# A change to a kernel

A Trainium2 kernel in raw Bass. Each change is traced through the code before it is run; then its result is given, and at the end why.

## The inputs

From the reference program:

~~~python
kernel_name = 'mk_decoder_postln_d1_seqx_r2_0c94f0'
~~~

The reference program's inputs, by name, type and shape:

~~~text
x: float32 [8, 1024, 512]
ctx_2048: float32 [8, 64, 1024]
mask_BxS2_if0: int32 [8, 64]
L0_attn_proj_mat: float32 [32, 128]
L0_attn_Wq: float32 [512, 512]
L0_attn_bq: float32 [512]
L0_attn_Wk: float32 [512, 512]
L0_attn_bk: float32 [512]
L0_attn_Wv: float32 [512, 512]
L0_attn_bv: float32 [512]
L0_attn_Wo: float32 [512, 512]
L0_attn_bo: float32 [512]
L0_xattn_W_in: float32 [512, 512]
L0_xattn_b_in: float32 [512]
L0_xattn_g_res: float32 [512]
L0_xattn_g_init: float32 [1024]
L0_ffn_weight: float32 [512, 512]
L0_ffn_bias: float32 [512]
~~~

## The kernel

This version passes the check below. Parts that the changes do not touch are left out, as marked.

~~~python
from contextlib import ExitStack
import numpy as np
import concourse.bass as bass
from concourse import mybir
from concourse.alu_op_type import AluOpType as ALU
F32 = mybir.dt.float32
F32R = mybir.dt.float32r
BF16 = mybir.dt.bfloat16
I32 = mybir.dt.int32
ACT = mybir.ActivationFunctionType
AX_X = mybir.AxisListType.X
P = 128
BATCH, SEQ, D = 8, 1024, 512
HEADS, DH, MAP = 16, 32, 128
PATCHES, DCTX = 64, 1024
KD = D // P
CHUNK = 512
TPC = CHUNK // P
CHUNKS = SEQ // CHUNK
HPG = P // DH
GROUPS = HEADS // HPG
UNIT = 1024
KPAIRS = CHUNKS * GROUPS
PAIRS_A = 2 * KPAIRS
START = 11
HALVES = 2
TPH = TPC // HALVES
ROW = D + 1
# ... lines 29 to 34 left out
TURNS = 1.0 / (2 * np.pi * np.sqrt(DH))
BLOCK = 32
FP6_MAX = 7.5
SCALE_MIN = 1e-30
NBLK = D // BLOCK
FP6_ROUND = 1.5 * 2.0 ** 20
EXPONENT = 0x7F800000
# ... lines 42 to 52 stand in the diff
        if mode == "first":
            return self.first[step]
        if mode == "tail":
            return self.tail[step] - self.left
        return self.full[step] - self.left
    def of(self, mode, step, by):
        return self.place(mode, step, back=by in self.left_over and step not in self.left_over)
    def at(self, i, mode, step, back=0):
        return i * self.n + self.place(mode, step, back)
    def ring(self, mode, step, depth):
        assert self.n % depth == 0
        return self.place(mode, step) % depth
# ... lines 65 to 68 left out
def attention_steps():
    K = lambda c, g: ("k", c, g)
    Q = lambda c, g: ("q", c, g)
    V = lambda c, t: ("v", c, t)
    W = lambda c, t: ("wo", c, t)
    kv = lambda w: ("kv", w)
    out = lambda w: ("out", w)
    sin = lambda w: ("sin", w)
    cos = lambda w: ("cos", w)
    wf = lambda n: ("wf", n)
    save, turned = (lambda n: ("kvsave", n)), (lambda n: ("kvt", n))
    stats, norm = (lambda c: ("stats", c)), (lambda c, h: ("norm", c, h))
    after = {
        11: [sin(11), Q(1, 1), cos(11), norm(1, 0), norm(1, 1), V(0, 0), out(10)],
        12: [sin(12), Q(1, 2), cos(12), V(0, 1), out(11)],
        13: [sin(13), Q(1, 3), cos(13), W(0, 0), W(0, 1), out(12)],
        14: [sin(14), K(0, 0), cos(14), W(0, 2), W(0, 3), stats(0), out(13)],
        15: [sin(15), K(0, 1), cos(15), V(0, 2), norm(0, 0), out(14), norm(0, 1)],
# ... lines 87 to 98 left out
    steps = []
# ... lines 100 to 103 left out
    left = {x for x in steps[turn:] if x not in own} | {out(15), stats(1)} | {norm(1, h) for h in range(2)} | {W(1, t) for t in range(TPC)}
    steps = steps[turn:] + steps[:turn]
    after = {
        0: [V(0, 0), sin(0), K(0, 2), ("halves", "q"), cos(0), V(0, 1)],
        1: [sin(1), K(0, 3), cos(1), V(0, 2), V(0, 3), V(1, 0), kv(0)],
        2: [sin(2), K(1, 0), cos(2), V(1, 1), kv(1)],
    }
    first = [K(0, 0), ("halves", "v"), K(0, 1)]
    for w in range(3):
# ... lines 113 to 125 stand in the diff
def attention(nc, x, xT, WqT, bq, WkT, bk, WvT, bv, WoT, bo, proj, eye, lens, triangle, WinT, g_res, Wf,
# ... lines 127 to 134 stand in the diff
    gemm_of = lambda w: ("k" if w < KPAIRS else "q", (w % KPAIRS) // GROUPS, w % GROUPS)
    ctx = ExitStack()
    with ctx:
        sb = lambda name, shape, dt=F32: ctx.enter_context(nc.sbuf_tensor(name, shape, dt))
        ps = lambda name, shape: ctx.enter_context(nc.psum_tensor(name, shape, F32))
# ... lines 140 to 147 stand in the diff
        ident, ends = kept.ident, kept.ends
        half_power = sb("half_power", [P, 2, TPC])
        eps = sb("eps", [P, 2, TPC])
        zero = sb("zero", [P, 1])
        ones_row = sb("ones_row", [PATCHES, 1])
        xt_hi = [sb(f"xt_hi{c}", [P, KD, CHUNK], F32R) for c in range(CHUNKS)]
        xt_lo = [sb(f"xt_lo{c}", [P, KD, CHUNK], F32R) for c in range(CHUNKS)]
# ... lines 155 to 160 left out
        att_hi = sb("att_hi", [P, GROUPS, CHUNK], F32R)
        att_lo = sb("att_lo", [P, GROUPS, CHUNK], F32R)
        spare_hi, spare_lo = (kept.fold[:, n * CHUNK:(n + 1) * CHUNK].bitcast(F32R) for n in range(2))
        res = sb("res", [P, TPC, ROW])
        stats = sb("stats", [P, TPC, 6])
        moments = sb("moments", [P, TPC, 2])
        counted = sb("counted", [P, 1])
        ln = sb("ln", [P, 6, TPC])
        phases = ps("phases", [P, HPG, CHUNK])
        kv_sum = ps("kv_sum", [P, GROUPS, 2 * MAP])
        out_part = [kv_sum[:, 2 * r:2 * r + 2, :].rearrange("p g m -> p (g m)") for r in range(2)]
        bank = [ps(f"bank{r}", [P, D]) for r in range(2)]
        xt_loaded = sem("xt_loaded")
        x_loaded = [sem(f"x_loaded{h}") for h in range(HALVES)]
        stored = [sem("stored0"), kept.stored]
        split_hi, x_split = sem("split_hi"), sem("x_split")
        x_biased = sem("x_biased")
        out_done, out_free = sem("out_done"), sem("out_free")
        product_done, bank_free, hi_ready = sem("product_done"), sem("bank_free"), sem("hi_ready")
        phase_ready, rounded, frac_ready = sem("phase_ready"), sem("rounded"), sem("frac_ready")
        sin_done, fold_ready = sem("sin_done"), sem("fold_ready")
        feat_ready, feat_used = sem("feat_ready"), sem("feat_used")
        kv_saved = sem("kv_saved")
        summed, stats_done, moments_done = sem("summed"), sem("stats_done"), sem("moments_done")
# ... lines 185 to 191 stand in the diff
        x_part_in, k_part_in = [sem(f"x_part_in{n}") for n in range(KD)], [sem(f"k_part_in{n}") for n in range(KD)]
# ... lines 193 to 216 stand in the diff
        const_loads += [(kept.patch_of_row[h * PATCHES:(h + 1) * PATCHES, :], places[1:PATCHES + 1].rearrange("(p a) -> p a", a=1))
                        for h in range(P // PATCHES)]
        BIASES, CONSTS = 16 * len(bias_loads), 16 * len(const_loads)
        xT_v = xT.rearrange("(k p) (c t) -> c p k t", p=P, t=CHUNK)
        x_v = x.rearrange("(c l p) d -> c p l d", p=P, l=TPC)
        normed_v = normed.rearrange("(c l p) d -> c p l d", p=P, l=TPC)
        LAST = BATCH
        LN_STEPS = 8
# ... lines 225 to 237 stand in the diff
            def load_xt(k):
                sp.wait_ge(x_split, k)
                sp.dma_start(kept.xt_raw[:], xT_v[k]).then_inc(xt_loaded, 16)
            def load_x(k):
                if isinstance(k, int) and k == 0:
                    sp.wait_ge(w_split["o"], KD)
# ... lines 244 to 253 stand in the diff
                    for n in range(KD):
                        sp.dma_start(kept.xt_raw[:, n, :], xT_v[0][:, n, :]).then_inc(x_part_in[n], 16)
# ... lines 256 to 262 stand in the diff
                    load_x(0)
                    load_xt(2)
# ... lines 265 to 271 stand in the diff
                    sp.wait_ge(out_done, out_order.at(i, mode, ("out", PAIRS_A - 2)) + 1)
                    for r, rows in enumerate(kept.first_rows):
                        sp.dma_start(rows, normed.rearrange("(n l p) d -> n p l d", p=P, l=PAIR)[r]).then_inc(kept.x_loaded[r], 16)
# ... lines 275 to 291 stand in the diff
                load_x(2 * i)
                if mode != "last":
                    load_xt(2 * i + 3)
            batch(0, "first")
# ... lines 296 to 300 left out
        def _(pool):
# ... lines 302 to 313 left out
            def add_bias(k):
                if isinstance(k, int) and k == 0:
                    pool.wait_ge(const_in, CONSTS)
                for h in range(HALVES):
                    pool.wait_ge(x_loaded[h], 16 * (k + 1))
# ... lines 319 to 325 stand in the diff
                def step(n, instruction):
                    instruction.then_inc(ln_step, 1)
                    pool.wait_ge(ln_step, base + n)
                pool.wait_ge(moments_done, k + 1)
                step(1, pool.tensor_tensor(shifted, var, eps[:, 0, :], ALU.add))
                step(2, pool.tensor_tensor(rstd, shifted, half_power[:, 0, :], ALU.pow))
                step(3, pool.tensor_tensor(vr, var, rstd, ALU.mult))
                step(4, pool.tensor_tensor(square, vr, rstd, ALU.mult))
# ... lines 334 to 353 stand in the diff
                    split(1, 0, 0, mode)
# ... lines 355 to 372 stand in the diff
            batch(0, "first")
            with pool.Fori(1, LAST - 1) as i:
                batch(i, "loop")
            batch(LAST - 1, "last")
            batch(LAST, "tail")
        @block.tensor
        def _(pe):
            def product(out, left_hi, left_lo, right_hi, right_lo, in_parts=False):
                for n in range(KD):
                    if in_parts:
                        pe.wait_ge(x_split if n == KD - 1 else x_part_lo, 1 if n == KD - 1 else n + 1)
                        pe.wait_ge(w_split["k"], n + 1)
                    pe.matmul(out, left_hi(n), right_hi(n), start=(n == 0), stop=False)
                    pe.matmul(out, left_hi(n), right_lo(n), start=False, stop=False)
                    last = pe.matmul(out, left_lo(n), right_hi(n), start=False, stop=(n == KD - 1))
                return last
            def key_phases(hi, lo):
                for t in range(TPC):
                    tok = slice(t * P, t * P + P)
# ... lines 392 to 404 stand in the diff
                    wait(pe, bank_free, i * order.n + max(places) + 1)
                for s in steps_of(mode):
# ... lines 407 to 482 left out
                    elif kind == "wo":
                        _, c, t = s
                        freed(n - 2)
                        pe.wait_ge(out_free, i * out_order.n + out_order.of(mode, ("out", KPAIRS + GROUPS * c + GROUPS - 1), s) + 1)
                        rows = slice(t * P, t * P + P)
                        product(b[:], lambda m: att_parts(c, m)[0][:, rows], lambda m: att_parts(c, m)[1][:, rows],
                                lambda m: whi["o"][:, m, :], lambda m: wlo["o"][:, m, :]).then_inc(product_done, 1)
                    elif kind == "ends":
                        pe.wait_ge(lens_ready, 1)
                        pe.wait_ge(out_free, out_order.at(i, mode, ("out", PAIRS_A - 1)) + 1)
                        pe.matmul(kv_sum[0:PATCHES, 0, 0:BATCH], triangle_sb[:], lens_f[:], start=True, stop=True).then_inc(ends_summed, 1)
# ... lines 494 to 506 stand in the diff
            batch(LAST, "tail")
        @block.scalar
        def _(act):
            def batch(i, mode):
                for s in steps_of(mode):
# ... lines 512 to 546 left out
                    elif kind in ("k", "q"):
# ... lines 548 to 550 left out
                        act.wait_ge(product_done, order.at(i, mode, s) + 1)
                        wait(act, phase_ready, PAIRS_A * batch_of(i, s) + w - 1)
                        act.activation(stack_hi[w % 2][:], b[:], ACT.Identity, bias=bias[kind][:, g:g + 1]).then_inc(hi_ready, 1)
                    elif kind == "out":
# ... lines 555 to 568 stand in the diff
                act.wait_ge(x_part_in[n], 16)
                act.activation(xt_hi[0][:, n, :], kept.xt_raw[:, n, :], ACT.Identity).then_inc(x_part_hi, 1)
                act.wait_ge(k_part_in[n], 16)
                act.activation(whi["k"][:, n, :], stage["k"][:, n, :], ACT.Identity).then_inc(w_hi_done["k"], 1)
# ... lines 573 to 580 left out
        def _(dve):
            def low_parts(m):
                for n in range(KD):
                    if m == "k":
                        dve.wait_ge(x_part_hi, n + 1)
                        last = dve.tensor_tensor(xt_lo[0][:, n, :], kept.xt_raw[:, n, :], xt_hi[0][:, n, :].bitcast(F32), ALU.subtract)
# ... lines 587 to 617 stand in the diff
                        dve.wait_ge(w_in["o"], 16)
                        dve.tensor_copy(whi["o"][:], stage["o"]).then_inc(w_hi_done["o"], 1)
                        dve.wait_ge(w_hi_done["o"], 1)
# ... lines 621 to 626 stand in the diff
                        b = bank[order.ring(mode, s, 2)]
                    if kind == "phase":
# ... lines 629 to 657 left out
                    elif kind == "kvt":
                        dve.wait_ge(product_done, n + 1)
                        dve.tensor_copy(kv_cols[:, :, 2 * s[1] * P:2 * (s[1] + 1) * P],
                                        b[:].rearrange("p (f n) -> p f n", f=2)).then_inc(bank_free, 1)
                    elif kind == "out":
                        w = s[1]
                        g = w % GROUPS
                        dve.wait_ge(hi_ready, hi_order.at(i, mode, s) + 1)
                        hi, lo = att_parts(w // GROUPS - CHUNKS, g)
                        dve.tensor_tensor(lo, out_part[w % len(out_part)], hi.bitcast(F32), ALU.subtract).then_inc(out_free, 1)
                    elif kind == "wo":
                        _, c, t = s
# ... lines 670 to 679 stand in the diff
                        dve.tensor_scalar(counted[:], stats[:, 0, 0:1], 1.0, None, ALU.mult)
                        for t in range(TPC):
                            last = dve.bn_aggr(moments[:, t, :], stats[:, t, :])
                        last.then_inc(moments_done, 1)
# ... lines 684 to 706 stand in the diff
                        dve.wait_ge(ends_step, 2)
                        dve.tensor_tensor(ends[:], ends[:], wrapped[:], ALU.add).then_inc(ends_step, 1)
                        dve.wait_ge(ends_step, 3)
                        dve.tensor_copy(all_ones[:], ones_row[:].to_broadcast([PATCHES, PATCHES])).then_inc(ends_step, 1)
                        dve.tensor_tensor(spread, ident[0:PATCHES, 0:PATCHES].unsqueeze(1).to_broadcast([PATCHES, BATCH, PATCHES]),
                                          ends[:].unsqueeze(2).to_broadcast([PATCHES, BATCH, PATCHES]), ALU.mult).then_inc(ends_step, 1)
                    elif kind == "repeats":
# ... lines 714 to 725 left out
                        dve.scalar_tensor_tensor(ends[:], repeats[:], NEVER, ends[:], ALU.mult, ALU.max)
            dve.memset(half_power[:, 0, :], -0.5)
            dve.memset(half_power[:, 1, :], 0.5)
# ... lines 729 to 747 stand in the diff
PAIRS = BATCH * SEQ // (PAIR * P)
PPB = SEQ // (PAIR * P)
BODY_BATCHES = 2
# ... lines 751 to 753 left out
RING = BODY
# ... lines 755 to 788 left out
    steps = [(what, of(what), *tile) for what, *tile in slot_order(mode, s)]
    return [x for x in steps if mode != "last" or x[0] not in OF_BATCH or x[1] < BODY]
def context_and_quantised(nc, normed, ctx_in, bf, kept, out):
    slots = {mode: [slot_steps(mode, s) for s in range(FFN if mode == "tail" else BODY)] for mode in ("first", "loop", "last", "tail")}
    GEMM = ("lin", "turn", "ffn", "back")
    every = {mode: [x for slot in slots[mode] for x in slot] for mode in slots}
    left = {x for x in every["loop"] if x[1] < 0}
    def order_of(*kinds):
        return Order([x for x in every["loop"] if x[0] in kinds], left, every["tail"], every["first"])
    GEMM = ("lin", "turn", "ffn", "back")
    order = order_of(*GEMM)
    hi_order = order_of("turn", "back")
    ctx = ExitStack()
    with ctx:
        sb = lambda name, shape, dt=F32: ctx.enter_context(nc.sbuf_tensor(name, shape, dt))
        ps = lambda name, shape: ctx.enter_context(nc.psum_tensor(name, shape, F32))
        sem = lambda name: ctx.enter_context(nc.semaphore(name))
        win_hi, win_lo, wf_hi, wf_lo, ident, ends = kept.win_hi, kept.win_lo, kept.wf_hi, kept.wf_lo, kept.ident, kept.ends
# ... lines 807 to 815 left out
        bank = [ps(f"bank2_{r}", [P, D]) for r in range(4)]
# ... lines 817 to 826 left out
        scaled = [sb(f"scaled{r}", [P, PAIR * D]) for r in range(2)]
        grid = sb("grid", [P, PAIR * D])
        quantised = sb("quantised", [P, PAIR * D])
        scale = [sb(f"scale{r}", [P, PAIR * NBLK]) for r in range(2)]
# ... lines 831 to 846 left out
        stored = [sem(f"stored2_{r}") for r in range(RING)]
        product_done, bank_free, hi_ready = sem("product2_done"), sem("bank2_free"), sem("hi2_ready")
# ... lines 849 to 855 left out
        normed_v = normed.rearrange("(n l p) d -> n p l d", p=P, l=PAIR)
# ... lines 857 to 875 left out
        def _(sp):
            def body(i, mode):
                for s, _ in slots_of(mode):
# ... lines 879 to 882 left out
                    if s in CONTEXT_LOADS[mode]:
                        b = BODY_BATCHES * i + s // PPB + 1
                        sp.wait_ge(patch_ready, b)
# ... lines 886 to 892 stand in the diff
        @block.gpsimd
        def _(pool):
            wide = lambda a: a[:].unsqueeze(2).to_broadcast([P, PAIR * NBLK, BLOCK])
            blocks = lambda a: a[:].rearrange("p (b j) -> p b j", j=BLOCK)
            def body(i, mode):
                for s, steps in slots_of(mode):
                    for step in steps:
# ... lines 900 to 906 left out
                        elif kind == "scale" and runs(mode, step):
# ... lines 908 to 910 left out
                            for t in TILES:
                                rows = scaled[k % 2][:, t * D:(t + 1) * D].rearrange("p (b j) -> p b j", j=BLOCK)
# ... lines 913 to 943 left out
            def product(o, hi, lo, w_hi, w_lo, closed):
                for n in range(KD):
                    cols = slice(n * P, n * P + P)
                    pe.matmul(o, hi[:, cols], w_hi[:, n, :], start=(n == 0), stop=False)
                    pe.matmul(o, hi[:, cols], w_lo[:, n, :], start=False, stop=False)
                    last = pe.matmul(o, lo[:, cols], w_hi[:, n, :], start=False, stop=(closed and n == KD - 1))
                return last
            def body(i, mode):
                def freed(*places):
                    wait(pe, bank_free, i * order.n + max(places) + 1)
# ... lines 954 to 1002 left out
            def store(i, k):
                pair = BODY * i + k
                act.wait_ge(normed3, PAIR * (pair + 1))
                act.dma_start(out_v[pair], xs[k % RING][:, :, 0:D]).then_inc(stored[k % RING], 16)
# ... lines 1007 to 1148 left out
    def __init__(self, nc, ctx):
        sb = lambda name, shape, dt=F32: ctx.enter_context(nc.sbuf_tensor(name, shape, dt))
        self.win_hi, self.win_lo = sb("win_hi", [P, KD, D], F32R), sb("win_lo", [P, KD, D], F32R)
        self.wf_hi, self.wf_lo = sb("wf_hi", [P, KD, D], F32R), sb("wf_lo", [P, KD, D], F32R)
        self.xt_raw = sb("xt_raw", [P, KD, CHUNK])
        self.kv_cols = sb("kv_cols", [P, 2, D])
        self.feat = [sb(f"feat{r}", [P, 2, UNIT]) for r in range(2)]
        self.fold = sb("fold", [P, UNIT])
        self.first_rows = [f[:].rearrange("p a n -> p (a n)")[:, 0:PAIR * ROW].rearrange("p (l n) -> p l n", l=PAIR) for f in self.feat]
        self.x_loaded = [ctx.enter_context(nc.semaphore(f"x2_loaded{r}")) for r in range(RING)]
        self.context_in = ctx.enter_context(nc.semaphore("context_in"))
        self.decay = sb("decay_sb", [PATCHES, P])
        self.patch_of_row = sb("patch_of_row", [P, 1])
        self.stored = ctx.enter_context(nc.semaphore("stored"))
        self.kv_rows = sb("kv_rows", [P, GROUPS, 2 * MAP])
        self.ident = sb("ident", [P, P])
        self.ends = sb("ends", [PATCHES, BATCH])
def program(nc, t, out):
    normed = nc.dram_tensor("normed", (BATCH * SEQ, ROW), F32, kind="Internal").ap()
    with ExitStack() as ctx:
        kept = Kept(nc, ctx)
# ... lines 1170 to 1182 left out
~~~

## The check

Each version is built for the chip and then run in the instruction-level simulator with its race detector on. The run must end, and the outputs must be finite and agree with the reference within bounds. A version can fail by a data race, a semaphore race, a deadlock, NaN or inf, wrong values, a read of memory that it has not written, or a refusal by the build. The simulator fills memory that was never written with NaN and refuses most reads of bytes that still belong to an earlier tile.

## Change 1, to the kernel above

~~~diff
--- before.py
+++ after.py
@@ -42,11 +42,11 @@
 MAGNITUDE = 0x7FFFFFFF
 NEVER = 2.0 ** 20
 class Order:
-    def __init__(self, steps, left, tail=None, first=None):
+    def __init__(self, steps, left, tail=None, first=None, added=()):
         self.full = {s: n for n, s in enumerate(steps)}
         self.first = {s: n for n, s in enumerate(s for s in first or steps if s not in left and s in self.full)}
-        self.tail = {s: n for n, s in enumerate(s for s in tail or steps if s in left and s in self.full)}
-        self.n, self.left, self.left_over = len(steps), len(self.tail), left
+        self.tail = {s: n for n, s in enumerate(s for s in tail or steps if (s in left and s in self.full) or s in added)}
+        self.n, self.left, self.left_over = len(steps), len(self.tail) - len(added), left
     def place(self, mode, step, back=0):
         if back:
             return self.first[step] - self.n
@@ -113,13 +113,13 @@
         first += [("phase", w)] + after[w]
     first += [x for x in steps[steps.index(("phase", 3)):] if x not in left]
     after = {
-        12: [sin(12), Q(1, 2), wf(0), cos(12), wf(1), out(11)],
-        13: [sin(13), Q(1, 3), cos(13), wf(2), W(0, 0), W(0, 1), out(12)],
-        14: [sin(14), cos(14), W(0, 2), W(0, 3), stats(0), out(13)],
-        15: [sin(15), cos(15), wf(3), out(14), wf(4), norm(0, 0), norm(0, 1), out(15), wf(5), W(1, 0), W(1, 1), ("ends",), W(1, 2), ("repeats",), W(1, 3),
-             stats(1), norm(1, 0), norm(1, 1)],
+        12: [sin(12), Q(1, 2), cos(12), out(11)],
+        13: [sin(13), Q(1, 3), cos(13), W(0, 0), out(12)],
+        14: [sin(14), cos(14), W(0, 1), W(0, 2), wf(0), out(13)],
+        15: [sin(15), cos(15), W(0, 3), stats(0), wf(1), out(14), wf(2), out(15), wf(3), norm(0, 0), norm(0, 1), ("ends",), W(1, 0),
+             ("repeats",), W(1, 1), W(1, 2), W(1, 3), stats(1), norm(1, 0), norm(1, 1)],
     }
-    tail = [("win",), out(10)]
+    tail = [out(10)]
     for w in range(START + 1, PAIRS_A):
         tail += [("phase", w)] + after[w]
     return steps, left, tail, first
@@ -127,8 +127,8 @@
               b_in, g_init, decay, places, ctx_in, kept, normed):
     steps, left, tail, first = attention_steps()
     assert {s for s in steps if s not in left} == {s for s in first if s[0] != "halves"}
-    GEMM = ("k", "q", "v", "wo", "kvt")
-    order_of = lambda *kinds: Order([s for s in steps if s[0] in kinds], left, tail, first)
+    GEMM = ("k", "q", "v", "wo", "kvt", "wf")
+    order_of = lambda *kinds: Order([s for s in steps if s[0] in kinds], left, tail, first, [s for s in tail if s[0] in kinds and s[0] == "wf"])
     order = order_of(*GEMM)
     out_order = order_of("out")
     hi_order = order_of("k", "q", "out")
@@ -140,8 +140,8 @@
         sem = lambda name: ctx.enter_context(nc.semaphore(name))
         whi = {"k": kept.win_hi, "v": kept.wf_hi, "q": sb("wq_hi", [P, KD, D], F32R), "o": sb("wo_hi", [P, KD, D], F32R)}
         wlo = {"k": kept.win_lo, "v": kept.wf_lo, "q": sb("wq_lo", [P, KD, D], F32R), "o": sb("wo_lo", [P, KD, D], F32R)}
-        proj_hi = sb("proj_hi", [P, 2, MAP], F32R)
-        proj_lo = sb("proj_lo", [P, 2, MAP], F32R)
+        proj_hi = sb("proj_hi", [P, MAP], F32R)
+        proj_lo = sb("proj_lo", [P, MAP], F32R)
         bias = {"k": sb("bk_col", [P, GROUPS]), "q": sb("bq_col", [P, GROUPS])}
         bv_all = sb("bv_all", [P, D])
         bo_all = sb("bo_all", [P, D])
@@ -185,7 +185,8 @@
         ln_step, normed_ready = sem("ln_step"), sem("normed_ready")
         in_rows = lambda a: a[:].rearrange("p a b -> p (a b)").rearrange("p (k o) -> p k o", k=KD)
         stage = {"v": in_rows(feat[3]), "k": in_rows(feat[1]), "q": in_rows(feat[2]), "o": res[:, :, 0:D]}
-        pstage = sb("proj_stage", [P, 2, MAP])
+        scratch = sb("scratch", [P, 2, D])
+        pstage = scratch[:, 0, 0:MAP]
         w_in = {m: sem(f"w{m}_in") for m in "vkqo"}
         bias_in, const_in, zeroed, proj_in, scaled = sem("bias_in"), sem("const_in"), sem("zeroed"), sem("proj_in"), sem("scaled")
         w_hi_done = {m: sem(f"w{m}_hi_done") for m in "vkqo"}
@@ -193,24 +194,25 @@
         x_part_hi, x_part_lo = sem("x_part_hi"), sem("x_part_lo")
         w_split = {m: sem(f"w{m}_split") for m in "vkqo"}
         proj_hi_done, proj_split = sem("proj_hi_done"), sem("proj_split")
-        wf_grid, wround, wq, win_stage = kept.xt_raw, v[0][:], v[1][:], v[0]
-        wf_bank = [phases[:, m, :] for m in range(KD)]
+        wf_grid, wround, wq, win_stage, x_last = kept.xt_raw, scratch[:, 0, :], scratch[:, 1, :], v[0], v[1]
         g_res_col = sb("g_res_col", [P, KD])
         all_ones = sb("all_ones", [PATCHES, PATCHES])
         repeats = sb("repeats", [PATCHES, BATCH])
-        spread = v[0][0:PATCHES, 0, :].rearrange("p (b q) -> p b q", b=BATCH)
-        equal = v[0][0:PATCHES, 1, :].rearrange("p (b q) -> p b q", b=BATCH)
+        spread = scratch[0:PATCHES, 0, :].rearrange("p (b q) -> p b q", b=BATCH)
+        equal = scratch[0:PATCHES, 1, :].rearrange("p (b q) -> p b q", b=BATCH)
         ends_rows = kv_sum[0:PATCHES, 2:4, :].rearrange("p g m -> p (g m)")
         lens_i, lens_f, wrapped = sb("lens_i", [PATCHES, BATCH], I32), sb("lens_f", [PATCHES, BATCH]), sb("wrapped", [PATCHES, BATCH])
         triangle_sb = sb("triangle_sb", [PATCHES, PATCHES])
         constants_in = sem("constants_in")
-        win_in, win_hi_done, win_split = sem("win_in"), sem("win_hi_done"), sem("win_split")
-        wf_turned, wf_hi_done, wf_split = sem("wf_turned"), sem("wf_hi_done"), sem("wf_split")
+        win_in, win_scaled, win_hi_done, win_split = sem("win_in"), sem("win_scaled"), sem("win_hi_done"), sem("win_split")
+        x_last_in, wf_hi_done = sem("x_last_in"), sem("wf_hi_done")
         lens_ready, ends_summed, ends_spread, ends_step = sem("lens_ready"), sem("ends_summed"), sem("ends_spread"), sem("ends_step")
         wf_in, wf_step, wf_moved = sem("wf_in"), sem("wf_step"), sem("wf_moved")
         wscale, winv = sb("wscale", [P, KD, NBLK]), sb("winv", [P, KD, NBLK])
         in_blocks = lambda a: a[:].rearrange("p k (b j) -> p k b j", j=BLOCK)
-        per_block = lambda a: a[:].unsqueeze(3).to_broadcast([P, KD, NBLK, BLOCK])
+        row_blocks = lambda a: a.rearrange("p (b j) -> p b j", j=BLOCK)
+        per_block = lambda a, n: a[:, n, :].unsqueeze(2).to_broadcast([P, NBLK, BLOCK])
+        PEAKS, ROUNDED, MOVED = 3, lambda n: 5 + 4 * n, lambda n: KD + 5 * n
         bias_loads = [(bv_all[:], bv.rearrange("(a n) -> a n", a=1).to_broadcast([P, D])), (bias["k"][:], bk), (bias["q"][:], bq)]
         const_loads = [(ident[:], eye), (bo_all[:], bo.rearrange("(a n) -> a n", a=1).to_broadcast([P, D])),
                        (g_res_col[:], g_res), (lens_i[:], lens), (triangle_sb[:], triangle), (kept.decay[:], decay)]
@@ -225,13 +227,13 @@
         in_half = lambda h: slice(h * TPH, h * TPH + TPH)
         first_uses = {mode: [next(s for s in order if s[0] in ("k", "v") and s[1] == c) for c in range(CHUNKS)]
                       for mode, order in (("first", first), ("loop", steps))}
-        first_uses["tail"] = []
+        first_uses["tail"], first_uses["last"] = [], first_uses["loop"]
         def att_parts(c, g):
             return (spare_hi, spare_lo) if c == 1 and g == 0 else (att_hi[:, g, :], att_lo[:, g, :])
         def batch_of(i, step):
             return i - 1 if step in left else i
         def steps_of(mode):
-            return {"tail": tail, "first": first, "loop": steps}[mode]
+            return {"tail": tail, "first": first, "loop": steps, "last": steps}[mode]
         block = ctx.enter_context(nc.Block())
         @block.sync
         def _(sp):
@@ -244,10 +246,10 @@
                 for h in range(HALVES):
                     wait(sp, stored[h], 16 * k)
                     sp.dma_start(res[:, in_half(h), 0:D], x_v[k][:, in_half(h), :]).then_inc(x_loaded[h], 16)
-            def store(k):
+            def store(k, last=False):
                 for h in range(HALVES):
                     sp.wait_ge(normed_ready, HALVES * k + h + 1)
-                    sp.dma_start(normed_v[k][:, in_half(h), :], res[:, in_half(h), :]).then_inc(stored[h], 16)
+                    sp.dma_start(normed_v[k][:, in_half(h), :], res[:, in_half(h), :]).then_inc(kept.stored if last else stored[h], 16)
             def batch(i, mode):
                 if mode == "first":
                     wk_v = WkT.rearrange("(k p) o -> p k o", p=P)
@@ -256,7 +258,7 @@
                         sp.dma_start(stage["k"][:, n, :], wk_v[:, n, :]).then_inc(k_part_in[n], 16)
                     sp.wait_ge(zeroed, 1)
                     for r in range(HPG):
-                        sp.dma_start(pstage[DH * r:DH * r + DH, r % 2, :], proj).then_inc(proj_in, 16)
+                        sp.dma_start(scratch[DH * r:DH * r + DH, 0, 0:MAP], proj).then_inc(proj_in, 16)
                     for m, w in (("v", WvT), ("q", WqT), ("o", WoT)):
                         sp.dma_start(stage[m], w.rearrange("(k p) o -> p k o", p=P)).then_inc(w_in[m], 16)
                     load_xt(1)
@@ -265,7 +267,8 @@
                     load_xt(3)
                     return
                 store(2 * i - 2)
-                load_x(2 * i - 1)
+                if mode != "tail":
+                    load_x(2 * i - 1)
                 if mode == "tail":
                     sp.dma_start(kv_rows[0:PATCHES, :, :].rearrange("p g m -> p (g m)"),
                                  places.rearrange("(a n) -> a n", a=1).to_broadcast([PATCHES, SEQ])).then_inc(constants_in, 16)
@@ -275,17 +278,19 @@
                     sp.wait_ge(out_done, out_order.at(i, mode, ("out", PAIRS_A - 1)) + 1)
                     sp.dma_start(kv_cols[:, 0, :], b_in.rearrange("(a n) -> a n", a=1).to_broadcast([P, D])).then_inc(constants_in, 16)
                     sp.dma_start(kv_cols[0:PATCHES, 1, :], g_init.rearrange("(a n) -> a n", a=1)[:, 0:D].to_broadcast([PATCHES, D])).then_inc(constants_in, 16)
-                    sp.wait_ge(wf_turned, KD)
+                    sp.wait_ge(product_done, order.at(i, mode, ("wf", KD - 1)) + 1)
                     sp.dma_start(kept.xt_raw[0:PATCHES, 0:2, :].rearrange("p a n -> p (a n)"), ctx_in[0]).then_inc(kept.context_in, 16)
                     sp.wait_ge(constants_in, 16 * 3)
-                    store(2 * i - 1)
-                    sp.wait_ge(stored[0], 16 * CHUNKS * LAST)
+                    store(2 * i - 1, last=True)
+                    sp.wait_ge(stored[0], 16 * (CHUNKS * LAST - 1))
                     return
                 if mode == "last":
                     sp.wait_ge(x_split, 2 * LAST)
                     sp.dma_start(wf_grid[:], Wf.rearrange("(k p) i -> p k i", p=P)).then_inc(wf_in, 16)
                     sp.wait_ge(feat_used, KPAIRS * i + GROUPS)
                     sp.dma_start(win_stage[:], WinT.rearrange("(k p) o -> p k o", p=P)).then_inc(win_in, 16)
+                    sp.wait_ge(feat_used, KPAIRS * (i + 1))
+                    sp.dma_start(x_last[:], x_v[2 * i + 1]).then_inc(x_last_in, 16)
                 else:
                     load_xt(2 * i + 2)
                 store(2 * i - 1)
@@ -319,7 +324,7 @@
                     for t in range(h * TPH, h * TPH + TPH):
                         last = pool.tensor_tensor(res[:, t, 0:D], res[:, t, 0:D], bo_all[:], ALU.add)
                     last.then_inc(x_biased, 1)
-            def powers(k):
+            def powers(k, last=False):
                 var = moments[:, :, 1]
                 shifted, rstd, vr, square, inv, scale = (ln[:, n, :] for n in range(6))
                 base = k * LN_STEPS
@@ -334,20 +339,45 @@
                 step(5, pool.tensor_tensor(shifted, square, eps[:, 1, :], ALU.add))
                 step(6, pool.tensor_tensor(inv, shifted, half_power[:, 0, :], ALU.pow))
                 step(7, pool.tensor_tensor(scale, rstd, inv, ALU.mult))
+                if last:
+                    for h in range(HALVES):
+                        pool.wait_ge(stored[h], 16 * k)
                 pool.tensor_tensor(res[:, :, RMS_COL:RMS_COL + 1].rearrange("p t o -> p (t o)"), shifted,
                                    half_power[:, 1, :], ALU.pow).then_inc(ln_step, 1)
-            def round_weight():
-                pool.wait_ge(wf_step, 6)
-                pool.tensor_tensor(wq, wf_grid[:], wround, ALU.add).then_inc(wf_moved, 1)
-                pool.wait_ge(wf_moved, 1)
-                pool.tensor_tensor(wq, wq, wround, ALU.subtract).then_inc(wf_moved, 1)
-                pool.wait_ge(wf_moved, 2)
-                pool.tensor_tensor(wf_grid[:], wq, wf_grid[:], ALU.subtract).then_inc(wf_moved, 1)
-            def dequantise_weight():
-                pool.wait_ge(wf_step, 8)
-                pool.tensor_tensor(wq, wq, wf_grid[:], ALU.subtract).then_inc(wf_moved, 1)
-                pool.wait_ge(wf_moved, 4)
-                pool.tensor_tensor(in_blocks(wf_grid), in_blocks(wq), per_block(wscale), ALU.mult).then_inc(wf_moved, 1)
+            def add_last_bias():
+                pool.wait_ge(x_last_in, 16)
+                for h in range(HALVES):
+                    for t in range(h * TPH, h * TPH + TPH):
+                        last = pool.tensor_tensor(x_last[:, t, :], x_last[:, t, :], bo_all[:], ALU.add)
+                    last.then_inc(x_biased, 1)
+            def quantise_weight():
+                pool.wait_ge(wf_step, PEAKS)
+                for n in range(KD):
+                    pool.tensor_tensor(row_blocks(wf_grid[:, n, :]), row_blocks(wf_grid[:, n, :]), per_block(winv, n), ALU.mult).then_inc(wf_moved, 1)
+                for n in range(KD):
+                    pool.wait_ge(wf_step, ROUNDED(n))
+                    pool.wait_ge(wf_moved, MOVED(n))
+                    pool.tensor_tensor(wq, wf_grid[:, n, :], wround, ALU.add).then_inc(wf_moved, 1)
+                    pool.wait_ge(wf_moved, MOVED(n) + 1)
+                    pool.tensor_tensor(wq, wq, wround, ALU.subtract).then_inc(wf_moved, 1)
+                    pool.wait_ge(wf_moved, MOVED(n) + 2)
+                    pool.tensor_tensor(wf_grid[:, n, :], wq, wf_grid[:, n, :], ALU.subtract).then_inc(wf_moved, 1)
+                    pool.wait_ge(wf_step, ROUNDED(n) + 2)
+                    pool.tensor_tensor(wq, wq, wf_grid[:, n, :], ALU.subtract).then_inc(wf_moved, 1)
+                    pool.wait_ge(wf_moved, MOVED(n) + 4)
+                    pool.tensor_tensor(row_blocks(wf_grid[:, n, :]), row_blocks(wq), per_block(wscale, n), ALU.mult).then_inc(wf_moved, 1)
+                pool.wait_ge(wf_moved, MOVED(KD))
+            def residual_weight(i):
+                pool.wait_ge(win_in, 16)
+                pool.wait_ge(product_done, order.at(i, "last", ("k", CHUNKS - 1, GROUPS - 1)) + 1)
+                for n in range(KD):
+                    pool.tensor_tensor(win_stage[:, n, :], win_stage[:, n, :], g_res_col[:, n:n + 1].to_broadcast([P, D]), ALU.mult).then_inc(win_scaled, 1)
+                for n in range(KD):
+                    pool.wait_ge(win_scaled, n + 1)
+                    pool.tensor_tensor(whi["k"][:, n, :], win_stage[:, n, :], zero[:].to_broadcast([P, D]), ALU.add).then_inc(win_hi_done, 1)
+                for n in range(KD):
+                    pool.wait_ge(win_hi_done, n + 1)
+                    pool.tensor_tensor(wlo["k"][:, n, :], win_stage[:, n, :], whi["k"][:, n, :].bitcast(F32), ALU.subtract).then_inc(win_split, 1)
             def batch(i, mode):
                 if mode == "first":
                     split(0, 1, 0, mode)
@@ -355,18 +385,18 @@
                     add_bias(0)
                     return
                 if mode == "tail":
-                    round_weight()
+                    add_last_bias()
+                    residual_weight(i - 1)
                     powers(2 * i - 2)
-                    dequantise_weight()
-                    add_bias(2 * i - 1)
-                    powers(2 * i - 1)
-                    pool.wait_ge(wf_moved, 5)
+                    powers(2 * i - 1, last=True)
                     return
                 split(i, 1, i, mode)
                 powers(2 * i - 2)
                 add_bias(2 * i - 1)
                 if mode != "last":
                     split(i + 1, 0, i, mode)
+                else:
+                    quantise_weight()
                 powers(2 * i - 1)
                 add_bias(2 * i)
             pool.wait_ge(zeroed, 1)
@@ -392,13 +422,13 @@
                     for n, (st, pr) in enumerate(((hi, proj_hi), (lo, proj_hi), (hi, proj_lo))):
                         for h in range(HPG):
                             rows = slice(DH * h, DH * h + DH)
-                            last = pe.matmul(phases[:, h, tok], st[rows, tok], pr[rows, h % 2, :], start=(n == 0), stop=(n == 2))
+                            last = pe.matmul(phases[:, h, tok], st[rows, tok], pr[rows, :], start=(n == 0), stop=(n == 2))
                 return last
             def query_phases(hi, lo):
                 for n, (st, pr) in enumerate(((hi, proj_hi), (lo, proj_hi), (hi, proj_lo))):
                     for h in range(HPG):
                         rows = slice(DH * h, DH * h + DH)
-                        last = pe.matmul(phases[:, h, :], pr[rows, h % 2, :], st[rows, :], start=(n == 0), stop=(n == 2))
+                        last = pe.matmul(phases[:, h, :], pr[rows, :], st[rows, :], start=(n == 0), stop=(n == 2))
                 return last
             def batch(i, mode):
                 def freed(*places):
@@ -494,13 +524,13 @@
                     elif kind == "repeats":
                         pe.wait_ge(ends_step, 5)
                         pe.matmul(ends_rows, all_ones[:], spread.rearrange("p b q -> p (b q)"), start=True, stop=True).then_inc(ends_spread, 1)
-                    elif kind == "wf" and s[1] == 5:
-                        pe.wait_ge(wf_moved, 5)
-                        pe.wait_ge(frac_ready, 2 * PAIRS_A * LAST)
-                        for m in range(KD):
-                            for o in range(KD):
-                                last = pe.transpose(wf_bank[m][:, o * P:(o + 1) * P], wf_grid[:, o, m * P:(m + 1) * P], ident[:])
-                            last.then_inc(wf_turned, 1)
+                    elif kind == "wf":
+                        m = s[1]
+                        pe.wait_ge(wf_moved, MOVED(KD))
+                        freed(n - 2)
+                        for o in range(KD):
+                            last = pe.transpose(b[:, o * P:(o + 1) * P], wf_grid[:, o, m * P:(m + 1) * P], ident[:])
+                        last.then_inc(product_done, 1)
             batch(0, "first")
             with pe.Fori(1, LAST) as i:
                 batch(i, "loop")
@@ -555,14 +585,10 @@
                         w = s[1]
                         act.wait_ge(out_done, out_order.at(i, mode, s) + 1)
                         act.activation(att_parts(w // GROUPS - CHUNKS, w % GROUPS)[0], out_part[w % len(out_part)], ACT.Identity).then_inc(hi_ready, 1)
-                    elif kind == "win":
-                        act.wait_ge(win_in, 16)
-                        for m in range(KD):
-                            act.activation(whi["k"][:, m, :], win_stage[:, m, :], ACT.Identity, scale=g_res_col[:, m:m + 1]).then_inc(win_hi_done, 1)
-                    elif kind == "wf" and s[1] == 5:
-                        for m in range(KD):
-                            act.wait_ge(wf_turned, m + 1)
-                            act.activation(whi["v"][:, m, :], wf_bank[m], ACT.Identity).then_inc(wf_hi_done, 1)
+                    elif kind == "wf":
+                        m = s[1]
+                        act.wait_ge(product_done, order.at(i, mode, s) + 1)
+                        act.activation(whi["v"][:, m, :], bank[order.ring(mode, s, 2)][:], ACT.Identity).then_inc(wf_hi_done, 1)
             for to, of in bias_loads:
                 act.dma_start(to, of).then_inc(bias_in, 16)
             for n in range(KD):
@@ -587,31 +613,24 @@
                         last.then_inc(x_split if n == KD - 1 else x_part_lo, 1)
                     dve.wait_ge(w_hi_done[m], n + 1)
                     dve.tensor_tensor(wlo[m][:, n, :], stage[m][:, n, :], whi[m][:, n, :].bitcast(F32), ALU.subtract).then_inc(w_split[m], 1)
-            def quantise_weight(n):
-                if n == 0:
-                    dve.wait_ge(const_in, CONSTS)
-                    dve.tensor_copy(lens_f[:], lens_i[:]).then_inc(lens_ready, 1)
-                    dve.wait_ge(wf_in, 16)
-                    dve.tensor_reduce(wscale[:], in_blocks(wf_grid), AX_X, ALU.max, apply_absolute_value=True).then_inc(wf_step, 1)
-                    dve.wait_ge(wf_step, 1)
-                    dve.tensor_scalar(wscale[:], wscale[:], 1.0 / FP6_MAX, SCALE_MIN, ALU.mult, ALU.max).then_inc(wf_step, 1)
-                    dve.wait_ge(wf_step, 2)
-                    dve.reciprocal(winv[:], wscale[:]).then_inc(wf_step, 1)
-                elif n == 1:
-                    dve.wait_ge(wf_step, 3)
-                    dve.tensor_tensor(in_blocks(wf_grid), in_blocks(wf_grid), per_block(winv), ALU.mult).then_inc(wf_step, 1)
-                elif n == 2:
-                    dve.wait_ge(wf_step, 4)
-                    dve.wait_ge(feat_used, KPAIRS * BATCH)
-                    dve.tensor_scalar(wround.bitcast(I32), wf_grid[:].bitcast(I32), EXPONENT, None, ALU.bitwise_and).then_inc(wf_step, 1)
-                    dve.wait_ge(wf_step, 5)
-                    dve.tensor_scalar(wround, wround, 1.0, FP6_ROUND, ALU.max, ALU.mult).then_inc(wf_step, 1)
-                elif n == 3:
-                    dve.wait_ge(wf_moved, 3)
-                    dve.scalar_tensor_tensor(wf_grid[:], wround, 2.0 ** -4 / FP6_ROUND, wf_grid[:], ALU.mult, ALU.is_equal).then_inc(wf_step, 1)
-                elif n == 4:
-                    dve.wait_ge(wf_step, 7)
-                    dve.scalar_tensor_tensor(wf_grid[:], wround, 2.0 ** -3 / FP6_ROUND, wf_grid[:], ALU.mult, ALU.mult).then_inc(wf_step, 1)
+            def weight_peaks():
+                dve.wait_ge(wf_in, 16)
+                dve.tensor_reduce(wscale[:], in_blocks(wf_grid), AX_X, ALU.max, apply_absolute_value=True).then_inc(wf_step, 1)
+                dve.wait_ge(wf_step, 1)
+                dve.tensor_scalar(wscale[:], wscale[:], 1.0 / FP6_MAX, SCALE_MIN, ALU.mult, ALU.max).then_inc(wf_step, 1)
+                dve.wait_ge(wf_step, 2)
+                dve.reciprocal(winv[:], wscale[:]).then_inc(wf_step, 1)
+            def weight_steps(n):
+                dve.wait_ge(wf_moved, n + 1)
+                dve.wait_ge(wf_step, ROUNDED(n) - 2)
+                dve.tensor_scalar(wround.bitcast(I32), wf_grid[:, n, :].bitcast(I32), EXPONENT, None, ALU.bitwise_and).then_inc(wf_step, 1)
+                dve.wait_ge(wf_step, ROUNDED(n) - 1)
+                dve.tensor_scalar(wround, wround, 1.0, FP6_ROUND, ALU.max, ALU.mult).then_inc(wf_step, 1)
+            def weight_ties(n):
+                dve.wait_ge(wf_moved, MOVED(n) + 3)
+                dve.scalar_tensor_tensor(wf_grid[:, n, :], wround, 2.0 ** -4 / FP6_ROUND, wf_grid[:, n, :], ALU.mult, ALU.is_equal).then_inc(wf_step, 1)
+                dve.wait_ge(wf_step, ROUNDED(n) + 1)
+                dve.scalar_tensor_tensor(wf_grid[:, n, :], wround, 2.0 ** -3 / FP6_ROUND, wf_grid[:, n, :], ALU.mult, ALU.mult).then_inc(wf_step, 1)
             def batch(i, mode):
                 for s in steps_of(mode):
                     if mode == "first" and s == ("phase", 3):
@@ -621,6 +640,14 @@
                         dve.tensor_tensor(wlo["o"][:], stage["o"], whi["o"][:].bitcast(F32), ALU.subtract).then_inc(w_split["o"], KD)
                     if s[0] == "halves":
                         low_parts(s[1])
+                    if mode == "last" and s == ("cos", 3):
+                        weight_peaks()
+                    elif mode == "last" and s == ("cos", 4):
+                        weight_steps(0)
+                    elif mode == "last" and s[0] == "cos" and 5 <= s[1] <= 8:
+                        weight_ties(s[1] - 5)
+                        if s[1] < 8:
+                            weight_steps(s[1] - 4)
                     kind, own = s[0], batch_of(i, s)
                     if kind in GEMM:
                         n = order.at(i, mode, s)
@@ -670,10 +697,11 @@
                         k = 2 * own + c
                         dve.wait_ge(product_done, n + 1)
                         dve.wait_ge(x_biased, HALVES * k + t // TPH + 1)
-                        last = dve.tensor_tensor(res[:, t, 0:D], b[:], res[:, t, 0:D], ALU.add)
+                        row = x_last[:, t, :] if mode == "tail" and c == CHUNKS - 1 else res[:, t, 0:D]
+                        last = dve.tensor_tensor(row, b[:], row, ALU.add)
                         last.then_inc(bank_free, 1)
                         dve.wait_ge(bank_free, n + 1)
-                        dve.bn_stats(stats[:, t, :], res[:, t, 0:D]).then_inc(stats_done, 1)
+                        dve.bn_stats(stats[:, t, :], row).then_inc(stats_done, 1)
                     elif kind == "stats":
                         k = 2 * own + s[1]
                         dve.wait_ge(stats_done, TPC * (k + 1))
@@ -684,23 +712,20 @@
                     elif kind == "norm":
                         k = 2 * own + s[1]
                         dve.wait_ge(ln_step, LN_STEPS * (k + 1))
+                        closing = mode == "tail" and s[1] == CHUNKS - 1
+                        if closing:
+                            dve.wait_ge(stored[s[2]], 16 * k)
                         for t in range(s[2] * TPH, s[2] * TPH + TPH):
-                            last = dve.tensor_scalar(res[:, t, 0:D], res[:, t, 0:D], moments[:, t, 0:1], ln[:, 5, t:t + 1],
+                            last = dve.tensor_scalar(res[:, t, 0:D], x_last[:, t, :] if closing else res[:, t, 0:D], moments[:, t, 0:1], ln[:, 5, t:t + 1],
                                                      ALU.subtract, ALU.mult)
                         last.then_inc(normed_ready, 1)
-                    elif kind == "wf" and s[1] < 5:
-                        quantise_weight(s[1])
                     elif kind == "wf":
-                        for m in range(KD):
-                            dve.wait_ge(wf_hi_done, m + 1)
-                            dve.tensor_tensor(wlo["v"][:, m, :], wf_bank[m], whi["v"][:, m, :].bitcast(F32), ALU.subtract).then_inc(wf_split, 1)
-                    elif kind == "win":
-                        for m in range(KD):
-                            dve.wait_ge(win_hi_done, m + 1)
-                            dve.scalar_tensor_tensor(wlo["k"][:, m, :], win_stage[:, m, :], g_res_col[:, m:m + 1],
-                                                     whi["k"][:, m, :].bitcast(F32), ALU.mult, ALU.subtract).then_inc(win_split, 1)
+                        m = s[1]
+                        dve.wait_ge(wf_hi_done, m + 1)
+                        dve.tensor_tensor(wlo["v"][:, m, :], b[:], whi["v"][:, m, :].bitcast(F32), ALU.subtract).then_inc(bank_free, 1)
                     elif kind == "ends":
                         dve.wait_ge(ends_summed, 1)
+                        dve.wait_ge(wf_moved, MOVED(KD))
                         dve.tensor_scalar(ends[:], kv_sum[0:PATCHES, 0, 0:BATCH], -1.0, None, ALU.add).then_inc(ends_step, 1)
                         dve.wait_ge(ends_step, 1)
                         dve.tensor_scalar(wrapped[:], ends[:], 0.0, float(SEQ), ALU.is_lt, ALU.mult).then_inc(ends_step, 1)
@@ -729,19 +754,21 @@
             dve.memset(eps[:, 0, :], LN_EPS)
             dve.memset(eps[:, 1, :], RMS_EPS)
             dve.memset(zero[:], 0.0)
-            dve.memset(ones_row[:], 1.0)
-            dve.memset(pstage[:], 0.0).then_inc(zeroed, 1)
+            dve.memset(ones_row[:], 1.0).then_inc(zeroed, 1)
             low_parts("k")
             dve.wait_ge(proj_in, 16 * HPG)
-            dve.tensor_scalar(pstage[:], pstage[:], TURNS, None, ALU.mult).then_inc(scaled, 1)
+            dve.tensor_scalar(pstage, pstage, TURNS, None, ALU.mult).then_inc(scaled, 1)
             dve.wait_ge(scaled, 1)
-            dve.tensor_copy(proj_hi[:], pstage[:]).then_inc(proj_hi_done, 1)
+            dve.tensor_copy(proj_hi[:], pstage).then_inc(proj_hi_done, 1)
             dve.wait_ge(proj_hi_done, 1)
-            dve.tensor_tensor(proj_lo[:], pstage[:], proj_hi[:].bitcast(F32), ALU.subtract).then_inc(proj_split, 1)
+            dve.tensor_tensor(proj_lo[:], pstage, proj_hi[:].bitcast(F32), ALU.subtract).then_inc(proj_split, 1)
+            dve.wait_ge(const_in, CONSTS)
+            dve.tensor_copy(lens_f[:], lens_i[:]).then_inc(lens_ready, 1)
             dve.wait_ge(bias_in, BIASES)
             batch(0, "first")
-            with dve.Fori(1, LAST) as i:
+            with dve.Fori(1, LAST - 1) as i:
                 batch(i, "loop")
+            batch(LAST - 1, "last")
             batch(LAST, "tail")
 PAIR = 2
 TILES = range(PAIR)
@@ -886,7 +913,7 @@
                         sp.dma_start(context, ctx_in[b]).then_inc(context_in, 16)
             CONTEXT_LOADS = {"first": (3, 5), "loop": (1, 5), "last": (1,)}
             body(0, "first")
-            sp.wait_ge(kept.stored, 16 * CHUNKS * BATCH)
+            sp.wait_ge(kept.stored, 16 * (CHUNKS * BATCH + 1))
             with sp.Fori(1, BODIES - 1) as i:
                 body(i, "loop")
             body(BODIES - 1, "last")
~~~

### Trace

1. Hunks in order.
- `Order` gains `added`, which enters `tail` only; `left` subtracts its length.
- The tail list `after` is rewritten: W(0,·), wf(0..3), stats(0), norm(0,·) and the out steps move.
- "wf" joins `GEMM`, so it uses `bank`, `product_done` and `bank_free`.
- `proj_hi`/`proj_lo` lose a dimension; `pstage` moves into the new `scratch`.
- `wround`, `wq`, `spread`, `equal` move to `scratch`; `x_last` is `v[1]`.
- `store(last=True)` puts both halves on `kept.stored`; `x_last` is loaded in "last".
- GpSimd gets `add_last_bias`, `quantise_weight`, `residual_weight`; DVE gets `weight_peaks/steps/ties` in "last".
- PE, ACT and DVE get per-bank wf steps. The last chunk's wo and norm use `x_last`. The second part waits for `16 * (CHUNKS * BATCH + 1)`.

2. Order numbering. wf is in no loop list, so `n` is unchanged. Loop 7 ends at place 8n - 1 - left. The tail begins at 8n - left and runs left + 4 steps without a gap. Each wf increments `product_done` once (PE) and `bank_free` once (DVE), so a later `dve.wait_ge(bank_free, n + 1)` still counts exactly. The two-bank ring alternates, since `n % depth == 0`.

3. Rounding chain. `weight_peaks` brings `wf_step` to 3; GpSimd's four multiplies bring `wf_moved` to 4. `weight_steps(0)` waits 3 and 4, giving 5 = ROUNDED(0). GpSimd's next three go 5, 6, 7; `weight_ties(0)` waits for 7 = MOVED(0)+3 and gives `wf_step` 6, 7; GpSimd waits for 7 and ends at 9 = MOVED(1). The middle trip n = 1: `weight_steps(1)` waits `wf_step` 7 and rewrites `wround` after both GpSimd reads (DVE already saw 7). The last trip, n = 3, ends at 24 = MOVED(4), which PE waits for before the transposes and DVE before `ends` reuses `scratch`. It balances.

4. `x_last`. Does `v[1]` still serve the kv matmuls? `sp.wait_ge(feat_used, KPAIRS * (i + 1))` is 64 for i = 7, all key pairs. `add_last_bias` waits `x_last_in` 16 and raises `x_biased` to 32; W(1,t) waits 31 or 32. The bytes exist before they are read.

5. Store counts. `kept.stored` receives 16 half-1 stores plus the last half-0 store, 17 × 16 = 272, which matches the new wait. Could the last half-0 store satisfy norm(1,1)'s `stored[1] >= 240` early? GpSimd's `powers(15, last=True)` waits 240 on both before the eighth `ln_step`, and norm(1,0) waits for that step; the last store follows norm(1,0). So 240 was already reached.

6. `residual_weight` writes `whi["k"]` after `product_done` passes K(1,3) of batch 7, so its readers are done; `win_in` covers `v[0]`. wf's ACT write to `whi["v"]` follows a later PE product, so the V products are done. `proj` fills all 128 partitions in four 32-row DMAs before the DVE scales it under `proj_in`, so dropping the memset leaves no unwritten byte.

7. The tail list moved W(0,·) against out. Who owns the attention buffers? `att_parts(c, g)` returns `spare` only for c = 1, g = 0; otherwise it returns `att_hi[:, g, :], att_lo[:, g, :]`, shared by both chunks. An out step w uses chunk `w // GROUPS - CHUNKS` and group `w % GROUPS`:
- out(12): 12 // 4 - 2 = 1, g = 0, spare buffer.
- out(13): chunk 1, g = 1, `att_hi[:, 1, :]`.
- out(14), out(15): chunk 1, g = 2 and 3.
Each W(0, t) reads `att_parts(0, m)` for m = 0..3, so it reads `att_hi[:, 1, rows]` and `att_lo[:, 1, rows]`.

8. Does every W(0,·) still come before out(13)? Before the change, list 14 was `W(0, 2), W(0, 3), stats(0), out(13)`: all four products preceded out(13), and PE's in-order `out_done` ordered the overwrite after the reads. Now list 13 has W(0,0), list 14 is `sin(14), cos(14), W(0, 1), W(0, 2), wf(0), out(13)`, and list 15 has `W(0, 3)` after `cos(15)`. So W(0,3), which reads tokens 384..511 of group 1, is issued on PE after out(13). The loop's own list 14 still places W(0,3) first, so only the tail is affected.

9. Does a wait hold ACT's write back? The out branch is `act.wait_ge(out_done, out_order.at(i, mode, s) + 1)` and then the activation into `att_parts(...)[0]`, all 512 tokens. That wait is met by PE's out(13), which precedes W(0,3). DVE then writes `att_lo[:, 1, :]` after `hi_ready`, again with no wait on W(0,3).

10. Does a wait hold PE's read to one side? W(0,3) waits `freed(n - 2)` and `out_free` for out(11). The GEMMs before it in the tail are W(0,2) and wf(0), so n - 2 is W(0,2), whose `bank_free` DVE raises before its out(13). Neither wait covers ACT's write. The engines run independently and only a semaphore orders them, as the Trainium skill's architecture page says. The left-out PE phase lines lie between; phase(15)'s inputs come from Q(1,3), in list 13, so no printed dependency reaches out(13)'s ACT or DVE write. Even if one did, W(0,3) would read chunk 1's group 1 in place of chunk 0's.

11. The counts, semaphores and new buffers close. The tail order does not: ACT's out(13) write of `att_hi[:, 1, :]` and DVE's write of `att_lo[:, 1, :]` are unordered with PE's W(0,3) read of the same bytes. That holds on every schedule, as no semaphore joins them, and the race detector should meet it first; wrong values in the last batch's chunk 0 would follow. The forecast is a data race.

Verdict before the run: it fails with a data race (chance of passing: 4 in 100).

### Result

The version failed with a data race.

~~~text
RaceCondition: Single-core race (core 0)
WRITE(att_hi) without proper synchronization with prior op READ(att_hi) which is PE instruction #8445, but this WRITE is only synchronized with PE instructions through #8428.
Prior Instruction I-3031 :  PE Matmult out=[dt.float32@bank0_set:[[512, 128], [1, 512]]] in=[dt.float32r@wo_lo_set+512:[[2048, 128], [1, 512]], dt.float32r@att_hi_set+896:[[2048, 128], [1, 128]]] start_tensor_calc=False stop_tensor_calc=False tile_size=(128, 128) tile_position=(0, 0) 
Current Instruction I-3879 : ACT Activation wait:S[out_done]>=62 out=[dt.float32r@att_hi_set+512:[[2048, 128], [1, 512]]] in=[dt.float32@kv_sum_set+512:[[1024, 128], [1, 512]], 0, 1, 0] func=ActivationFunctionType.Identity  update:S[hi_ready]++1
~~~

## Trying a fix

Steps 7 to 11 found this. The reported write, `att_hi_set+512` under `out_done` >= 62, is ACT's out(13); the read, `att_hi_set+896`, is W(0,3) on group 1. The repair is to restore the tail's lost order: W(0,3) before out(13), as the loop has it.

~~~diff
--- before.py
+++ after.py
@@ -116,6 +116,6 @@
         12: [sin(12), Q(1, 2), cos(12), out(11)],
         13: [sin(13), Q(1, 3), cos(13), W(0, 0), out(12)],
-        14: [sin(14), cos(14), W(0, 1), W(0, 2), wf(0), out(13)],
-        15: [sin(15), cos(15), W(0, 3), stats(0), wf(1), out(14), wf(2), out(15), wf(3), norm(0, 0), norm(0, 1), ("ends",), W(1, 0),
+        14: [sin(14), cos(14), W(0, 1), W(0, 2), W(0, 3), wf(0), out(13)],
+        15: [sin(15), cos(15), stats(0), wf(1), out(14), wf(2), out(15), wf(3), norm(0, 0), norm(0, 1), ("ends",), W(1, 0),
              ("repeats",), W(1, 1), W(1, 2), W(1, 3), stats(1), norm(1, 0), norm(1, 1)],
     }
~~~

PE now issues all four W(0,t) before out(13), so ACT's `out_done` wait, and through `hi_ready` DVE's, also covers W(0,3)'s reads. The step set and its length stay, places are derived from the list, and every engine walks that list, so ring and counts follow. The main risk is a second fault in the new `scratch`, `x_last` or store paths, which the early race could have hidden. Chance of passing: 85 in 100.

The patched version passed the check.

The run confirms that W(0,3) ahead of out(13) removes the race, and the check found no second fault behind it; the patched version was not run on a chip. The patch cures the fault and gives up only the change's placing of W(0,3) after wf(0) and out(13). Against the forecast's "every engine walks that list": PE, ACT and DVE loop over `steps_of(mode)`, while the sync engine and GpSimd have their own tail code.

## Why change 1 failed

A buffer reused under another index may be overwritten only after its old readers, and a completion semaphore covers only what its engine issued up to the increment and what that engine had waited for by then. Before the change, list 14's `W(0, 2), W(0, 3), stats(0), out(13)` put every chunk-0 product first, so ACT's wait covered the reads too.

The Trainium skill's architecture page calls unsynchronised access to the same memory a real hazard, so on a chip W(0,3) could multiply chunk 1's values in place of chunk 0's (not run).

The trace in hindsight. Steps 7 to 10 decided it, and they hold: the shared buffer, W(0,3) placed after out(13), and no wait between. The result settles step 10's doubt about the left-out PE phase lines: nothing in them orders the two. The message names `att_hi` only; step 9's second overwrite, of `att_lo[:, 1, :]`, is not shown by the run, and the patched version orders it too, since DVE waits for `hi_ready`, which ACT raises after out(13). The wrong values that step 11 expects were not seen in a run.

To carry over. When a step list shared by several engines is reordered, check for each buffer that is reused under another index that all its old readers still come before the step whose semaphore releases the overwrite, or that another wait holds the overwrite until they are done.
